# A change to a kernel

A Trainium2 kernel in raw Bass. Each change is traced through the code before it is run; then its result is given, and at the end why.

## The inputs

The reference program's inputs, by name, type and shape:

~~~text
L0_attn_a_X_embed: float32 [8, 512, 256]
L0_attn_a_Wq: float32 [256, 256]
L0_attn_a_bq: float32 [256]
L0_attn_a_Wk: float32 [256, 256]
L0_attn_a_bk: float32 [256]
L0_attn_a_Wv: float32 [256, 256]
L0_attn_a_bv: float32 [256]
L0_attn_a_Wo: float32 [256, 256]
L0_attn_a_bo: float32 [256]
L0_attn_b_W_qkv: float32 [256, 768]
L0_attn_b_b_qkv: float32 [768]
L0_attn_b_W_out: float32 [256, 256]
L0_attn_b_b_out: float32 [256]
L0_attn_b_rel_bias: float32 [513, 16]
L0_ffn_Wg: float32 [256, 8]
L0_ffn_Ws1: float32 [256, 512]
L0_ffn_Ws3: float32 [256, 512]
L0_ffn_Ws2: float32 [512, 256]
L0_ffn_We1: float32 [8, 256, 512]
L0_ffn_We3: float32 [8, 256, 512]
L0_ffn_We2: float32 [8, 512, 256]
~~~

## The kernel

This version passes the check below. Parts that the changes do not touch are left out, as marked.

~~~python
import concourse.bass as bass
from concourse import mybir
from contextlib import ExitStack
F32 = mybir.dt.float32
F32R = mybir.dt.float32r
ALU = mybir.AluOpType
ACT = mybir.ActivationFunctionType
AX = mybir.AxisListType
P = 128
D = 256
KD = D // P
HEADS = 16
DH = D // HEADS
T = 4096
TILES = T // P
EPS = 1e-5
def wait(eng, sem, value):
    if not isinstance(value, int) or value > 0:
        eng.wait_ge(sem, value)
def wait_apart(eng, sem, value):
# ... lines 21 to 28 stand in the diff
    G = 4
    EXT_COPIES = P // TILES
    SCALE = 1.0 / D
    We1, We3, We2 = experts
# ... lines 33 to 44 stand in the diff
        ident = sb("ident", [P, P])
        ident_r = sb("ident_r", [P, P], F32R)
        w_qkv = sb("w_qkv", [P, KD, 3 * D])
        w_o = sb("w_o", [P, KD, D])
# ... lines 49 to 54 stand in the diff
        rstd = sb("rstd", [P, 2])
        xn = sb("xn", [P, 2, D])
        xn_T = sb("xn_T", [P, 2, KD, P])
        qk = sb("qk", [P, 2, 2 * D])
        v_t = sb("v_t", [P, 2, D])
        parts = sb("parts", [P, 2, HEADS, 8, DH])
        qk_T = sb("qk_T", [P, 2, HT, HEADS, R], F32R)
        k_T = sb("k_T", [P, 2, HT, HEADS * R], F32R)
# ... lines 63 to 67 left out
        rs_t = sb("rs_t", [P, 2, HEADS])
# ... lines 69 to 74 left out
        S = [pb(f"s{i}") for i in range(4)]
        M = [pb(f"m{i}") for i in range(3)]
        RS = pb("rs")
# ... lines 78 to 80 left out
        w_high_ready = sem("w_high_ready")
        w_low_ready = sem("w_low_ready")
        split_stored = [sem(f"split_stored{p}") for p in range(2)]
        blank = sb("blank", [P, ROW])
# ... lines 85 to 90 stand in the diff
        ident_ready = sem("ident_ready")
        x_loaded = [sem(f"x_loaded{p}") for p in range(2)]
        stats_done = sem("stats_done")
        mv_done = sem("mv_done")
        pool_step = sem("pool_step")
        xn_ready = sem("xn_ready")
# ... lines 97 to 100 left out
        qk_ready = sem("qk_ready")
        v_ready = sem("v_ready")
        v_stored = [sem(f"v_stored{p}") for p in range(2)]
        hi_ready = sem("hi_ready")
        parts_ready = sem("parts_ready")
        t_ps = sem("t_ps")
        t_by_act = sem("t_by_act")
        t_by_dve = sem("t_by_dve")
        k_T_moved = [sem(f"k_T_moved{n}") for n in range(4)]
        s_done = sem("s_done")
        k_T_padded = sem("k_T_padded")
# ... lines 112 to 125 left out
        block = ctx.enter_context(nc.Block())
# ... lines 127 to 132 left out
        def has(i, back):
            return not isinstance(i, int) or i >= back
# ... lines 135 to 143 left out
        def _(sp):
            def load_x(j, p, h):
                tile = j % TILES if isinstance(j, int) else sp.snap(j % TILES, min_val=0, max_val=TILES - 1)
                wait(sp, xn_ready, j - 1)
                sp.dma_start(x_t[:, p, :], x_in[bass.ts(tile, P), :]).then_inc(x_loaded[p], 16)
            def store_v(j, p, h):
                wait(sp, v_ready, j + 1)
                sp.dma_start(v_d[bass.ts(j, P), :], v_t[:, p, :]).then_inc(v_stored[p], 16)
            def move_k(j, p, n):
                wait(sp, t_by_dve if n % 2 else t_by_act, 2 * j + 1 + n // 2)
                if n == 0:
                    wait(sp, s_done, 16 * (j - 1))
                sp.dma_start(k_T[0:64, p, :, n * P:(n + 1) * P].bitcast(F32),
                             qk_T[64:P, p, :, 4 * n:4 * n + 4, :].rearrange("p e c r -> p e (c r)").bitcast(F32))\
                    .then_inc(k_T_moved[n], 16)
            def post_loads(j, p, h):
# ... lines 160 to 165 left out
                sp.dma_start(v_p[:, p, :], v_d[bass.ts(j, P), :]).then_inc(post_loaded[p], 16)
                sp.dma_start(x_p[:, p, :], x_in[bass.ts(j, P), :]).then_inc(post_loaded[p], 16)
                wait(sp, rs_stored, 16 * (j + 1))
                sp.dma_start(rs_t[:, p, :], rs_d.rearrange("e (r c) -> (e r) c", c=HEADS)[bass.ts(j, P), :])\
                    .then_inc(post_loaded[p], 16)
            def store_y(j, p, h):
                wait(sp, y_ready, j + 1)
                sp.dma_start(x_out[bass.ts(j, P), :], y_t[:, p, :]).then_inc(y_stored[p], 16)
            def load_raw(j, p, h):
                fixed = isinstance(j, int)
# ... lines 176 to 180 left out
            def store_split(j, p, h):
                wait_apart(sp, w_low_ready, j + 1)
                sp.dma_start(up_d[bass.ts(h, P), :, p * WU:(p + 1) * WU], w_split[:, p, :, 0:WU].bitcast(F32))\
# ... lines 184 to 206 stand in the diff
                if has(i, 1):
                    post_loads(i - 1, 1 - p, h - 1 + p)
                if has(i, 2):
                    store_y(i - 2, p, h - 1)
                for n in range(4):
                    move_k(i + 1, 1 - p, n)
                load_raw(i + 1, 1 - p, h + p)
# ... lines 214 to 219 stand in the diff
            run(sp, step)
            post_loads(TILES - 1, 1, TILES // 2 - 1)
            store_y(TILES - 2, 0, TILES // 2 - 1)
            store_y(TILES - 1, 1, TILES // 2 - 1)
            sp.wait_ge(blanks_filled, 16 * len(token_rows))
# ... lines 225 to 227 left out
            for p in range(2):
                sp.wait_ge(split_stored[p], 2 * 16 * (TILES // 2))
                sp.wait_ge(y_stored[p], 16 * (TILES // 2))
# ... lines 231 to 252 stand in the diff
                                        ALU.subtract, ALU.mult).then_inc(xn_ready, 1)
            def split(j, p, h):
                wait(pool, qk_ready, j + 1)
                wait_apart(pool, t_ps, 4 * (j - 1))
                for m, hi, lo in ((0, slice(0, 2), slice(2, 4)), (1, slice(4, 8, 2), slice(5, 8, 2))):
                    src = qk[:, p, m * D:(m + 1) * D].rearrange("p (c x) -> p c x", x=DH).unsqueeze(1)\
                        .broadcast_to([P, 2, HEADS, DH])
                    nc.gpsimd.tensor_scalar(parts[:, p, :, hi, :].rearrange("p c a x -> p a c x").bitcast(F32R), src,
                                            1.0, None, ALU.mult)\
                        .then_inc(hi_ready, 1)
                for m, hi, lo in ((0, slice(0, 2), slice(2, 4)), (1, slice(4, 8, 2), slice(5, 8, 2))):
                    src = qk[:, p, m * D:(m + 1) * D].rearrange("p (c x) -> p c x", x=DH).unsqueeze(1)\
                        .broadcast_to([P, 2, HEADS, DH])
                    wait(pool, hi_ready, 2 * j + 1 + m)
                    nc.gpsimd.tensor_tensor(parts[:, p, :, lo, :].rearrange("p c a x -> p a c x").bitcast(F32R), src,
                                            parts[:, p, :, hi, :].rearrange("p c a x -> p a c x"), ALU.subtract).then_inc(parts_ready, 1)
            def weigh(j, p, h):
# ... lines 270 to 273 left out
                nc.gpsimd.tensor_tensor(o_t[:, p, :].rearrange("p (c x) -> p c x", x=DH),
                                        v_p[:, p, :].rearrange("p (c x) -> p c x", x=DH),
                                        rs_t[:, p, :].unsqueeze(2).broadcast_to([P, HEADS, DH]),
                                        ALU.mult).then_inc(out_ready, 1)
            def split_weights(j, p, h):
                wait(pool, raw_loaded[p], 32 * (h + 1))
                wait_apart(pool, split_stored[p], 32 * h)
                nc.gpsimd.tensor_copy(w_split[:, p, 0, :], w_raw[:, p, :]).then_inc(w_high_ready, 1)
# ... lines 282 to 293 stand in the diff
                normalise(i + 3, 1 - p, h + 1 + p)
                split(i + 2, p, h + 1)
                split_weights(i, p, h)
            run(pool, step)
# ... lines 298 to 303 stand in the diff
        def _(act):
            def copy_xn_T(j, p, h):
                wait(act, xt_ps, j + 1)
                wait(act, v_ps, j - 1)
                nc.scalar.activation(xn_T[:, p, :, :], M[XT_BANK][:, 0:D].rearrange("p (k t) -> p k t", k=KD),
                                     ACT.Copy).then_inc(xn_T_ready, 1)
            def copy_t(j, p, n):
                wait(act, t_ps, 4 * j + n + 1)
                wait(act, s_done, 16 * (j - 1))
                wait(act, k_T_moved[n], 16 * (j - 1))
                nc.scalar.activation(t_out(p, n), M[T_BANK[n]][:].rearrange("p (c e r) -> p c e r", c=4, e=HT), ACT.Copy)\
                    .then_inc(t_by_act, 1)
            def exp(i, p, g, e):
# ... lines 317 to 321 left out
                nc.scalar.activation(e_t[:, g, e, :], S[e][:], ACT.Exp, bias=shift,
                                     scale=-1.0, accum_out=den[:, g, e:e + 1]).then_inc(exp_done, 1)
            def copy_rs(j):
                wait(act, rs_done, 4 * (j + 1))
                wait(act, rs_stored, 16 * j)
                nc.scalar.activation(rs_sb[:].rearrange("p (r c) -> p r c", c=HEADS),
                                     RS[:].rearrange("p (c r) -> p r c", c=HEADS), ACT.Copy).then_inc(rs_copied, 1)
            def copy_o_T(j):
                wait(act, ot_ps, j + 1)
# ... lines 331 to 338 stand in the diff
                for s in range(16):
                    exp(i, p, s // 4, s % 4)
                    if s == ACT_OT and has(i, 2):
                        copy_o_T(i - 2)
                    if s == ACT_RS and has(i, 1):
# ... lines 344 to 346 left out
                    if s in ACT_T:
                        copy_t(i + 1, 1 - p, ACT_T[s])
# ... lines 349 to 352 left out
        @block.vector
        def _(dve):
            def statistics(j, p):
                wait(dve, x_loaded[p], 16 * (j // 2 + 1) if isinstance(j, int) else 8 * (j - p) + 16)
                wait(dve, mv_done, j)
                nc.vector.bn_stats(stats[:], x_t[:, p, :]).then_inc(stats_done, 1)
                wait(dve, stats_done, j + 1)
                wait_apart(dve, xn_ready, j - 1)
                nc.vector.bn_aggr(mean_var[:, p, :], stats[:]).then_inc(mv_done, 1)
            def add_qk(j, p):
                wait(dve, qk_ps, j + 1)
                wait(dve, parts_ready, 2 * (j - 1))
                nc.vector.tensor_tensor(qk[:, p, :], M[QK_BANK][:], b_qkv[:, 0:2 * D], ALU.add).then_inc(qk_ready, 1)
            def add_v(j, p):
                wait(dve, v_ps, j + 1)
                wait(dve, v_stored[p], 16 * (j // 2) if isinstance(j, int) else 8 * (j - p))
                nc.vector.tensor_tensor(v_t[:, p, :], M[V_BANK][:, 0:D], b_qkv[:, 2 * D:3 * D], ALU.add)\
                    .then_inc(v_ready, 1)
            def copy_t(j, p, n):
                wait(dve, t_ps, 4 * j + n + 1)
                wait(dve, s_done, 16 * (j - 1))
                wait(dve, k_T_moved[n], 16 * (j - 1))
                nc.vector.tensor_copy(t_out(p, n), M[T_BANK[n]][:].rearrange("p (c e r) -> p c e r", c=4, e=HT))\
                    .then_inc(t_by_dve, 1)
            def maximum(i, g, e):
                wait(dve, s_done, 16 * i + 4 * g + e + 1)
                nc.vector.tensor_reduce(neg_max[:, 4 * (g % 2) + e:4 * (g % 2) + e + 1], S[e][:], AX.X, ALU.min)\
                    .then_inc(max_done, 1)
            def invert(group, gp):
                wait(dve, exp_done, 4 * (group + 1))
                nc.vector.reciprocal(inv[:, gp, :], den[:, gp, :]).then_inc(inv_done, 1)
            def add_residual(j, p):
                wait(dve, wo_ps, j + 1)
# ... lines 386 to 406 stand in the diff
                    if s in DVE_INV and has(4 * i, -DVE_INV[s]):
                        invert(4 * i + DVE_INV[s], DVE_INV[s] % 4)
                    if s == DVE_Y and has(i, 2):
                        add_residual(i - 2, p)
                    if s in DVE_T:
                        copy_t(i + 1, 1 - p, DVE_T[s])
                    if s == DVE_STATS:
                        statistics(i + 3, 1 - p)
# ... lines 415 to 422 left out
        @block.tensor
        def _(pe):
            def transpose_x(j, p):
                wait(pe, xn_ready, j + 1)
                wait(pe, y_ready, j - 3)
                wait(pe, xn_T_ready, j)
                for k in range(KD):
                    last = nc.tensor.transpose(M[XT_BANK][:, k * P:(k + 1) * P], xn[:, p, k * P:(k + 1) * P], ident[:])
                last.then_inc(xt_ps, 1)
# ... lines 432 to 445 stand in the diff
                                            start=k == 0, stop=k == KD - 1)
# ... lines 447 to 457 stand in the diff
                    wait(pe, xn_T_ready, j + 2)
                for c in range(4):
                    last = nc.tensor.transpose(M[T_BANK[n]][:, c * P:(c + 1) * P].bitcast(F32R),
                                               parts[:, p, 4 * n + c, :, :].rearrange("p a x -> p (a x)")
                                               .bitcast(F32R), ident_r[:])
                last.then_inc(t_ps, 1)
# ... lines 464 to 475 stand in the diff
                last.then_inc(rs_done, 1)
            def transpose_o(j, p):
                wait(pe, out_ready, j + 1)
                if isinstance(j, int) and j >= TILES - 2:
                    wait(pe, t_by_dve, 2 * (TILES + 1))
# ... lines 481 to 484 left out
            def output(j, p):
                wait(pe, o_T_ready, j + 1)
                for k in range(KD):
# ... lines 488 to 504 stand in the diff
                        wait(pe, t_by_act, 2 * (i + 1))
                        wait(pe, t_by_dve, 2 * (i + 1))
                    if s % 4 == 0:
                        wait(pe, k_T_moved[s // 4], 16 * (i + 1))
                    scores(i, p, s // 4, s % 4)
                    if s in PE_R and has(4 * i, -PE_R[s]):
                        g = PE_R[s] % 4
                        row_sums(i, 4 * i + PE_R[s], g)
                    if s == PE_OT and has(i, 2):
                        transpose_o(i - 2, p)
                    if s == PE_WO and has(i, 2):
# ... lines 516 to 520 left out
                    if s in PE_QK:
                        project_qk(i + 2, p, PE_QK.index(s))
                    if s == PE_V:
                        project_v(i + 2, p)
# ... lines 525 to 531 left out
    nc.clear_and_free_semaphores(sems)
    nc.all_engine_barrier()
MAX_REL = 256
SEQ = 512
# ... lines 536 to 596 stand in the diff
        def sb(name, shape, dt=F32):
            return ctx.enter_context(nc.sbuf_tensor("ab_" + name, shape, dt))
        def pb(name):
            return ctx.enter_context(nc.psum_tensor("ab_" + name, [P, 512], F32))
        sems = []
        def sem(name):
            sems.append(nc.alloc_semaphore("ab_" + name))
            return sems[-1]
# ... lines 605 to 609 left out
        b_qkv = sb("b_qkv", [P, 3 * D])
        b_o = sb("b_o", [P, D])
        minus_half = sb("minus_half", [P, 1])
        toep = sb("toep", [P, HEADS, TOEP])
        x_t = sb("x_t", [P, 2, D])
        stats = sb("stats", [P, 6])
        mean_var = sb("mean_var", [P, 2, 2])
        rstd = sb("rstd", [P, 2])
        xn = sb("xn", [P, 2, D])
        xn_T = sb("xn_T", [P, 2, KD, P])
        qk = sb("qk", [P, 2 * D])
        parts = sb("parts", [P, 2, HEADS, 4, DH])
        q_T = sb("q_T", [P, HEADS // 2, SEQ], F32R)
        q_apart = sb("q_apart", [P, 2, HEADS, P], F32R)
        k_T = sb("k_T", [P, 2, HEADS // 2, SEQ], F32R)
# ... lines 625 to 634 left out
        S = [pb(f"s{i}") for i in range(3)]
# ... lines 636 to 638 left out
        w_loaded = sem("w_loaded")
        toep_loaded = [sem(f"toep_loaded{q}") for q in range(4)]
        wq_scaled = sem("wq_scaled")
        ident_zeroed = sem("ident_zeroed")
# ... lines 643 to 649 left out
        pool_step = sem("pool_step")
        xn_ready = sem("xn_ready")
# ... lines 652 to 655 left out
        qk_ready = sem("qk_ready")
        v_ready = sem("v_ready")
        hi_ready = sem("hi_ready")
        parts_ready = sem("parts_ready")
        t_ps = sem("t_ps")
        t_by_act = sem("t_by_act")
        t_by_dve = sem("t_by_dve")
# ... lines 663 to 681 left out
        block = ctx.enter_context(nc.Block())
# ... lines 683 to 690 left out
        def has(i, back):
            return not isinstance(i, int) or i >= back
# ... lines 693 to 721 left out
        def _(sp):
            def load_x(j, k):
                tile = j % N if isinstance(j, int) else sp.snap(j % N, min_val=0, max_val=N - 1)
                wait(sp, xn_ready, j - 1)
                sp.dma_start(x_t[:, k % 2, :], x_in[bass.ts(tile, P), :]).then_inc(x_loaded[k % 2], 16)
            def move_q(j, k):
                wait_apart(sp, t_by_act, 3 * j + 1)
                wait_apart(sp, t_by_dve, j + 1)
                wait_apart(sp, s_done, 16 * (j - 1))
                at = k % IB * P
                for lo in (0, 64):
                    sp.dma_start(q_apart[lo:lo + 64, k % 2, lo // 64:HEADS:2, :].bitcast(F32),
                                 q_T[lo:lo + 64, :, at:at + P].bitcast(F32)).then_inc(q_moved[k % 2], 16)
            def load_xp(i, k):
                wait(sp, y_ready, i - 1)
                sp.dma_start(x_p[:, k % 2, :], x_in[bass.ts(i, P), :]).then_inc(xp_loaded[k % 2], 16)
            def store_y(j, k):
                wait(sp, y_ready, j + 1)
                sp.dma_start(x_out[bass.ts(j, P), :], y_t[:, k % 2, :]).then_inc(y_stored[k % 2], 16)
            sp.dma_start(w_qkv[:], W_qkv.rearrange("(k p) n -> p k n", p=P)).then_inc(w_loaded, 16)
            sp.dma_start(b_qkv[:], b_qkv_d.partition_broadcast(P)).then_inc(w_loaded, 16)
            sp.dma_start(w_o[:], W_out.rearrange("(k p) n -> p k n", p=P)).then_inc(w_loaded, 16)
            sp.dma_start(b_o[:], b_out.partition_broadcast(P)).then_inc(w_loaded, 16)
# ... lines 745 to 769 left out
        def _(pool):
            unity = o_t[:, 0, 0:P]
            nc.gpsimd.memset(unity, 0.0).then_inc(ident_zeroed, 1)
            nc.gpsimd.memset(minus_half[:], -0.5).then_inc(ident_zeroed, 1)
            nc.gpsimd.memset(v_t[:], 0.0).then_inc(v_cleared, 1)
            pool.wait_ge(ident_zeroed, 2)
            nc.gpsimd.affine_select(out=unity, in_=unity, compare_op=ALU.not_equal, fill=1.0, base=0,
                                    pattern=[[-1, P]], channel_multiplier=1).then_inc(ident_ready, 1)
# ... lines 778 to 780 left out
            nc.gpsimd.memset(v_t[:].rearrange("p b i h w -> p (b i h) w")[:, :, DH:DH + 1], 1.0).then_inc(v_ones, 1)
            def normalise(j, k):
                p = k % 2
                wait_apart(pool, mv_done, j + 1)
                nc.gpsimd.tensor_scalar(rstd[:, p:p + 1], mean_var[:, p, 1:2], EPS, None, ALU.add)\
                    .then_inc(pool_step, 1)
                wait(pool, pool_step, 2 * j + 1)
                nc.gpsimd.tensor_tensor(rstd[:, p:p + 1], rstd[:, p:p + 1], minus_half[:], ALU.pow)\
                    .then_inc(pool_step, 1)
                wait(pool, pool_step, 2 * j + 2)
                wait_apart(pool, xt_ps, j - 1)
                nc.gpsimd.tensor_scalar(xn[:, p, :], x_t[:, p, :], mean_var[:, p, 0:1], rstd[:, p:p + 1],
                                        ALU.subtract, ALU.mult).then_inc(xn_ready, 1)
            def split(j):
                wait(pool, qk_ready, j + 1)
                wait_apart(pool, t_ps, 4 * (j - 1) if in_prologue(j) else 4 * j)
                for m in range(2):
                    nc.gpsimd.tensor_scalar(high_part(j, m).bitcast(F32R), unsplit(j, m), 1.0, None, ALU.mult)\
                        .then_inc(hi_ready, 1)
                if not in_prologue(j):
                    for m in range(2):
                        wait(pool, hi_ready, 2 * j + 1 + m)
                        nc.gpsimd.tensor_tensor(low_part(j, m).bitcast(F32R), unsplit(j, m), high_part(j, m),
                                                ALU.subtract).then_inc(parts_ready, 1)
# ... lines 805 to 821 left out
        def t_out(n, k):
            at, pairs = k % IB * P, slice(n % 2 * 4, n % 2 * 4 + 4)
# ... lines 824 to 838 left out
        def _(act):
# ... lines 840 to 844 left out
            def copy_t(j, k, n):
                wait(act, t_ps, 4 * j + n + 1)
                wait(act, s_done, t_out_free(j, k, n))
                nc.scalar.activation(t_out(n, k), psum_heads(M[T_BANK[n]][:]), ACT.Copy).then_inc(t_by_act, 1)
# ... lines 849 to 898 left out
        def _(dve):
            def statistics(j, k):
                wait(dve, x_loaded[k % 2], own(j, k))
                wait(dve, mv_done, j)
                nc.vector.bn_stats(stats[:], x_t[:, k % 2, :]).then_inc(stats_done, 1)
                wait(dve, stats_done, j + 1)
                wait_apart(dve, xn_ready, j - 1)
                nc.vector.bn_aggr(mean_var[:, k % 2, :], stats[:]).then_inc(mv_done, 1)
# ... lines 907 to 917 left out
            def copy_t(j, k, n):
                wait(dve, t_ps, 4 * j + n + 1)
                wait(dve, s_done, t_out_free(j, k, n))
                nc.vector.tensor_copy(t_out(n, k), psum_heads(M[T_BANK[n]][:])).then_inc(t_by_dve, 1)
            def add_bias(i, k, s):
                n = 16 * i + s
                at = SEQ - P - k % IB * P
# ... lines 925 to 1000 left out
        def _(pe):
# ... lines 1002 to 1012 left out
            def project_qk(j, k):
                wait(pe, xn_T_ready, j + 1)
                if in_prologue(j):
                    wait(pe, qk_ready, j)
                else:
                    wait(pe, t_by_act, 3 * j - 1)
                for c in range(KD):
                    last = nc.tensor.matmul(QK(j), xn_T[:, k % 2, c, :], w_qkv[:, c, 0:2 * D],
                                            start=c == 0, stop=c == KD - 1)
                last.then_inc(qk_ps, 1)
            def project_v(j, k):
                if in_prologue(j):
                    wait(pe, v_ready, j)
                else:
                    wait(pe, t_by_act, 3 * j)
                wait(pe, y_ready, j - AHEAD - 2)
                for c in range(KD):
                    last = nc.tensor.matmul(V(j), xn_T[:, k % 2, c, :], w_qkv[:, c, 2 * D:3 * D],
                                            start=c == 0, stop=c == KD - 1)
                last.then_inc(v_ps, 1)
# ... lines 1033 to 1154 left out
E = 8
TOP = 2
FF = 512
# ... lines 1158 to 1161 left out
GT = 2
PAIRS = TILES // GT
STEPS = PAIRS * KF
PAIR = GT * P
# ... lines 1166 to 1168 left out
ROW = D + TOP + 1
SLOTS = 4
SLOT_W = KD * 2 * 2 * FF + KF * 2 * D
PASSES = ((0, 0), (0, 1), (1, 0))
def up_weights(k, part, col):
    at = (k * 2 + part) * 2 * FF + col
    return slice(at, at + FF)
def up_block(k, part, col):
    at = (k * 2 + part) * 2 * FF + col
    return slice(at, at + P)
def down_weights(k, part):
    at = KD * 2 * 2 * FF + (k * 2 + part) * D
    return slice(at, at + D)
def build_ffn(nc, tag, x_in, Wg, Ws1, Ws3, Ws2, up_d, down_d, x_out, rows_d):
    with ExitStack() as ctx:
        def sb(name, shape, dt=F32):
            return ctx.enter_context(nc.sbuf_tensor(tag + name, shape, dt))
        def sem(name):
            return ctx.enter_context(nc.semaphore(tag + name))
        RX, RL = 8, 4
# ... lines 1189 to 1191 left out
        minus_half = sb("minus_half", [P, 2])
# ... lines 1193 to 1201 left out
        mean_var = sb("mean_var", [P, RX, GT, 2])
        rstd = sb("rstd", [P, RX, GT])
# ... lines 1204 to 1219 left out
        before = sb("before", [P, E, E])
# ... lines 1221 to 1252 left out
        x_t = late[:, 0:4 * ROW].rearrange("p (r n) -> p r n", r=4)
# ... lines 1254 to 1285 left out
        pool_step = sem("pool_step")
        shift_ready = sem("shift_ready")
        xn_ready = sem("xn_ready")
# ... lines 1289 to 1309 left out
        w_loaded = [sem(f"w_loaded{i}") for i in range(SLOTS)]
# ... lines 1311 to 1332 left out
        block = ctx.enter_context(nc.Block())
# ... lines 1334 to 1418 left out
        def _(pool):
# ... lines 1420 to 1423 left out
            nc.gpsimd.affine_select(out=ident[:], in_=ident[:], compare_op=ALU.not_equal, fill=1.0, base=0,
                                    pattern=[[-1, P]], channel_multiplier=1).then_inc(consts_ready, 1)
            nc.gpsimd.affine_select(out=fold[:], in_=fold[:], compare_op=ALU.not_equal, fill=1.0, base=0,
                                    pattern=[[-1, E]], channel_multiplier=1).then_inc(consts_ready, 1)
            pool.wait_ge(consts_ready, 5)
            nc.gpsimd.affine_select(out=fold[:], in_=fold[:], compare_op=ALU.not_equal, fill=1.0, base=-E,
                                    pattern=[[-1, E]], channel_multiplier=1).then_inc(consts_ready, 1)
# ... lines 1431 to 1457 left out
            def distances():
                pool.wait_ge(s_low_ready, 2 * KF)
                for h in range(2):
                    nc.gpsimd.iota(apart_i[:, h, 0:TILES * E], pattern=[[E, TILES], [1, E]], base=-P * h,
                                   channel_multiplier=-1).then_inc(earlier_step, 1)
                    nc.gpsimd.iota(apart_i[:, h, TILES * E:NW], pattern=[[1, E]], base=E * P,
                                   channel_multiplier=-1).then_inc(earlier_step, 1)
# ... lines 1465 to 1471 left out
            def triangles():
# ... lines 1473 to 1476 left out
                nc.gpsimd.affine_select(out=below[:], in_=below[:], compare_op=ALU.is_gt, fill=0.0, base=0,
                                        pattern=[[1, P]], channel_multiplier=-1).then_inc(route_consts, 1)
                nc.gpsimd.affine_select(out=before[:], in_=before[:], compare_op=ALU.is_gt, fill=0.0, base=0,
                                        pattern=[[1, E], [-1, E]], channel_multiplier=0).then_inc(route_consts, 1)
# ... lines 1481 to 1543 left out
        def _(act):
            def normalise(u):
                r = u % RX
                wait(act, shift_ready, u + 1)
                for i in range(GT):
                    last = nc.scalar.activation(xn_all[:, GT * u + i, 0:D], xn_all[:, GT * u + i, 0:D], ACT.Identity,
                                                bias=shift[:, r, i:i + 1], scale=rstd[:, r, i:i + 1])
                last.then_inc(xn_ready, 1)
# ... lines 1552 to 1626 left out
        def _(dve):
# ... lines 1628 to 1894 left out
        def _(pe):
            def transpose_tokens(u):
                wait(pe, xn_ready, u + 1)
# ... lines 1898 to 2071 left out
def build_network(nc, x, a_w, b_w, f_w, out):
    def dram(name, shape):
        return nc.dram_tensor(name, shape, F32).ap()
    x1, x2, x3 = [dram(name, (T + P, D)) for name in ("after_a", "after_f1", "after_b")]
    v_d = dram("a_values", (T + 2 * P, D))
    rs_d = dram("a_row_sums", (TILES * 4, SEQ))
    token_rows = [dram("token_rows" + n, (T + P, ROW)) for n in "12"]
    ext_d = dram("bias_rows", (HEADS, P * EXT))
    up_d = dram("experts_up", (E * D, 2, 2 * FF))
# ... lines 2081 to 2091 stand in the diff
A_NAMES = ["L0_attn_a_" + n for n in ("Wq", "bq", "Wk", "bk", "Wv", "bv", "Wo", "bo")]
B_NAMES = ["L0_attn_b_" + n for n in ("W_qkv", "b_qkv", "W_out", "b_out", "rel_bias")]
F_NAMES = ["L0_ffn_" + n for n in ("Wg", "Ws1", "Ws3", "Ws2", "We1", "We3", "We2")]
def kernel(**inputs):
# ... lines 2096 to 2103 left out
    aps = {name: nc.dram_tensor(name, a.shape, mybir.dt.from_np(a.dtype), kind="ExternalInput").ap()
# ... lines 2105 to 2110 left out
~~~

## The check

Each version is built for the chip and then run in the instruction-level simulator with its race detector on. The run must end, and the outputs must be finite and agree with the reference within bounds. A version can fail by a data race, a semaphore race, a deadlock, NaN or inf, wrong values, a read of memory that it has not written, or a refusal by the build. The simulator fills memory that was never written with NaN and refuses most reads of bytes that still belong to an earlier tile.

## Change 1, to the kernel above

~~~diff
--- before.py
+++ after.py
@@ -21,8 +21,8 @@
     wait(eng, sem, value)
     if not isinstance(value, int):
         eng.nop(nofuse=True)
-def build_attention_a(nc, x_in, Wq, bq, Wk, bk, Wv, bv, Wo, bo, x_out, v_d, rs_d, token_rows, ext_sb, ext_d,
-                      experts, up_d, down_d, sems_so_far):
+def build_attention_a(nc, x_in, Wq, bq, Wk, bk, Wv, bv, Wo, bo, x_out, v_d, rs_d, token_rows, rel_bias, ext_d,
+                      experts, up_d, down_d):
     HT = 4
     R = P // HT
     L = R * HEADS
@@ -33,12 +33,14 @@
     UP_ROWS = [w.rearrange("e d f -> (e d) f") for w in (We1, We3)]
     DOWN_ROWS = We2.rearrange("e f d -> (e f) d")
     WU, WD = FF, D
+    NR = 2 * MAX_REL + 1
+    LO = EXT // 2 - MAX_REL
     with ExitStack() as ctx:
         def sb(name, shape, dt=F32):
             return ctx.enter_context(nc.sbuf_tensor("aa_" + name, shape, dt))
         def pb(name):
             return ctx.enter_context(nc.psum_tensor("aa_" + name, [P, 512], F32))
-        sems = list(sems_so_far)
+        sems = []
         def sem(name):
             sems.append(nc.alloc_semaphore("aa_" + name))
             return sems[-1]
@@ -49,6 +51,11 @@
         b_qkv = sb("b_qkv", [P, 3 * D])
         b_o = sb("b_o", [P, D])
         minus_half = sb("minus_half", [P, 1])
+        ext_sb = sb("ext_sb", [HEADS, EXT])
+        r_t = sb("r_t", [P, NR // P, HEADS])
+        r_last = sb("r_last", [1, HEADS])
+        minus_flip = sb("minus_flip", [P, P])
+        minus_one = sb("minus_one", [1, 1])
         x_t = sb("x_t", [P, 2, D])
         stats = sb("stats", [P, 6])
         mean_var = sb("mean_var", [P, 2, 2])
@@ -85,6 +92,14 @@
         blank_ready = sem("blank_ready")
         blanks_filled = sem("blanks_filled")
         ext_stored = sem("ext_stored")
+        r_loaded = sem("r_loaded")
+        flip_zeroed = sem("flip_zeroed")
+        flip_ready = sem("flip_ready")
+        flip_ps = sem("flip_ps")
+        mid_ready = sem("mid_ready")
+        ext_ready = sem("ext_ready")
+        wqk_loaded = sem("wqk_loaded")
+        wv_loaded = sem("wv_loaded")
         w_loaded = sem("w_loaded")
         wq_scaled = sem("wq_scaled")
         ident_zeroed = sem("ident_zeroed")
@@ -184,23 +199,27 @@
                     .then_inc(split_stored[p], 16)
                 sp.dma_start(down_d[bass.ts(j, P), :, :], w_split[:, p, :, WU:WU + WD].bitcast(F32))\
                     .then_inc(split_stored[p], 16)
-            for w, part in ((Wq, 0), (Wk, 1), (Wv, 2)):
+            def load_weight(w, b, part, loaded):
                 sp.dma_start(w_qkv[:, :, part * D:(part + 1) * D], w.rearrange("(k p) n -> p k n", p=P))\
-                    .then_inc(w_loaded, 16)
-            for b, part in ((bq, 0), (bk, 1), (bv, 2)):
-                sp.dma_start(b_qkv[:, part * D:(part + 1) * D], b.partition_broadcast(P)).then_inc(w_loaded, 16)
+                    .then_inc(loaded, 16)
+                sp.dma_start(b_qkv[:, part * D:(part + 1) * D], b.partition_broadcast(P)).then_inc(loaded, 16)
+            load_x(0, 0, 0)
+            load_x(1, 1, 0)
+            load_weight(Wq, bq, 0, wqk_loaded)
+            load_weight(Wk, bk, 1, wqk_loaded)
+            load_weight(Wv, bv, 2, wv_loaded)
+            load_x(2, 0, 1)
             sp.dma_start(w_o[:], Wo.rearrange("(k p) n -> p k n", p=P)).then_inc(w_loaded, 16)
             sp.dma_start(b_o[:], bo.partition_broadcast(P)).then_inc(w_loaded, 16)
-            load_x(0, 0, 0)
-            load_x(1, 1, 0)
-            load_x(2, 0, 1)
+            sp.dma_start(r_t[:], rel_bias[0:NR - 1, :].rearrange("(a p) h -> p a h", p=P)).then_inc(r_loaded, 16)
+            sp.dma_start(r_last[:], rel_bias[NR - 1:NR, :]).then_inc(r_loaded, 16)
+            for n in range(4):
+                move_k(0, 0, n)
+            store_v(0, 0, 0)
+            store_v(1, 1, 0)
             sp.wait_ge(blank_ready, 1)
             for rows_d in token_rows:
                 sp.dma_start(rows_d[T:T + P, :], blank[:]).then_inc(blanks_filled, 16)
-            store_v(0, 0, 0)
-            store_v(1, 1, 0)
-            for n in range(4):
-                move_k(0, 0, n)
             load_raw(0, 0, 0)
             def step(i, p, h):
                 load_x(i + 3, 1 - p, h + 1 + p)
@@ -214,6 +233,8 @@
                 if has(i, 1):
                     store_split(i - 1, 1 - p, h - 1 + p)
                 store_v(i + 2, p, h + 1)
+                if not has(i, 1):
+                    sp.wait_ge(ext_ready, 2)
                 sp.dma_start(ext_d.rearrange("h (p w) -> h p w", p=P)[:, bass.ts(i, EXT_COPIES), :],
                              ext_sb[:].unsqueeze(1).broadcast_to([HEADS, EXT_COPIES, ext_sb.shape[1]]))\
                     .then_inc(ext_stored, 16)
@@ -231,22 +252,22 @@
                 sp.wait_ge(v_stored[p], 16 * (TILES // 2 + 1))
         @block.gpsimd
         def _(pool):
-            nc.gpsimd.memset(blank[:], 0.0).then_inc(blank_ready, 1)
+            nc.gpsimd.memset(minus_half[:], -0.5).then_inc(ident_zeroed, 1)
             nc.gpsimd.memset(ident[:], 0.0).then_inc(ident_zeroed, 1)
-            pool.wait_ge(ident_zeroed, 1)
+            pool.wait_ge(ident_zeroed, 2)
             nc.gpsimd.affine_select(out=ident[:], in_=ident[:], compare_op=ALU.not_equal, fill=1.0, base=0,
                                     pattern=[[-1, P]], channel_multiplier=1).then_inc(ident_ready, 1)
             pool.wait_ge(ident_ready, 1)
             nc.gpsimd.tensor_copy(ident_r[:], ident[:]).then_inc(ident_ready, 1)
-            nc.gpsimd.memset(minus_half[:], -0.5).then_inc(ident_zeroed, 1)
-            pool.wait_ge(ident_zeroed, 2)
-            def normalise(j, p, h):
+            def root(j, p):
                 wait_apart(pool, mv_done, j + 1)
                 nc.gpsimd.tensor_scalar(rstd[:, p:p + 1], mean_var[:, p, 1:2], EPS, None, ALU.add)\
                     .then_inc(pool_step, 1)
                 wait(pool, pool_step, 2 * j + 1)
                 nc.gpsimd.tensor_tensor(rstd[:, p:p + 1], rstd[:, p:p + 1], minus_half[:], ALU.pow)\
                     .then_inc(pool_step, 1)
+            def normalise(j, p, h):
+                root(j, p)
                 wait(pool, pool_step, 2 * j + 2)
                 wait_apart(pool, xt_ps, j - 1)
                 nc.gpsimd.tensor_scalar(xn[:, p, :], x_t[:, p, :], mean_var[:, p, 0:1], rstd[:, p:p + 1],
@@ -282,12 +303,23 @@
                 wait_apart(pool, w_high_ready, j + 1)
                 nc.gpsimd.tensor_tensor(w_split[:, p, 1, :], w_raw[:, p, :], w_split[:, p, 0, :].bitcast(F32),
                                         ALU.subtract).then_inc(w_low_ready, 1)
-            pool.wait_ge(w_loaded, 8 * 16)
-            normalise(0, 0, 0)
-            normalise(1, 1, 0)
-            split(0, 0, 0)
+            root(0, 0)
+            root(1, 1)
+            pool.wait_ge(pool_step, 4)
+            nc.gpsimd.memset(k_T[64:P, :, :, :].rearrange("p b e c -> p (b e c)").bitcast(F32), 0.0)\
+                .then_inc(k_T_padded, 1)
+            pool.wait_ge(k_T_padded, 1)
+            nc.gpsimd.memset(minus_flip[:], 0.0).then_inc(flip_zeroed, 1)
+            nc.gpsimd.memset(minus_one[:], -1.0).then_inc(flip_ready, 1)
+            pool.wait_ge(flip_zeroed, 1)
+            nc.gpsimd.affine_select(out=minus_flip[:], in_=minus_flip[:], compare_op=ALU.not_equal, fill=-1.0,
+                                    base=-(P - 1), pattern=[[1, P]], channel_multiplier=1).then_inc(flip_ready, 1)
+            nc.gpsimd.memset(blank[:], 0.0).then_inc(blank_ready, 1)
+            pool.wait_ge(xn_ready, 2)
             normalise(2, 0, 1)
+            pool.wait_ge(parts_ready, 2)
             split(1, 1, 0)
+            pool.wait_ge(w_loaded, 2 * 16)
             def step(i, p, h):
                 if has(i, 1):
                     weigh(i - 1, 1 - p, h - 1 + p)
@@ -298,6 +330,9 @@
             weigh(TILES - 1, 1, TILES // 2 - 1)
         def t_out(p, n):
             return qk_T[:, p, :, 4 * n:4 * n + 4, :].rearrange("p e c r -> p c e r")
+        def both(a, p, m):
+            return a[:, p, m * D:(m + 1) * D].rearrange("p (c x) -> p c x", x=DH).unsqueeze(1)\
+                .broadcast_to([P, 2, HEADS, DH])
         T_BANK = [0, 2, 0, 1]
         XT_BANK, QK_BANK, V_BANK, OT_BANK, WO_BANK = 1, 2, 0, 1, 1
         @block.scalar
@@ -331,8 +366,15 @@
                 wait(act, wo_ps, j)
                 nc.scalar.activation(o_T[:], M[OT_BANK][:, 0:D].rearrange("p (k t) -> p k t", k=KD), ACT.Copy)\
                     .then_inc(o_T_ready, 1)
+            def first_high(m):
+                hi = slice(0, 2) if m == 0 else slice(4, 8, 2)
+                act.wait_ge(qk_ready, 1)
+                nc.scalar.activation(parts[:, 0, :, hi, :].rearrange("p c a x -> p a c x").bitcast(F32R),
+                                     both(qk, 0, m), ACT.Copy).then_inc(hi_ready, 1)
             copy_xn_T(0, 0, 0)
             copy_xn_T(1, 1, 0)
+            first_high(0)
+            first_high(1)
             copy_t(0, 0, 0)
             copy_t(0, 0, 2)
             def step(i, p, h):
@@ -386,21 +428,42 @@
                 wait(dve, xb_ready, j + 1)
                 wait(dve, y_stored[p], 16 * (j // 2) if isinstance(j, int) else 8 * (j - p))
                 nc.vector.tensor_tensor(y_t[:, p, :], M[WO_BANK][:, 0:D], xb[:, p, :], ALU.add).then_inc(y_ready, 1)
-            nc.vector.memset(k_T[64:P, :, :, :].rearrange("p b e c -> p (b e c)").bitcast(F32), 0.0)\
-                .then_inc(k_T_padded, 1)
-            dve.wait_ge(w_loaded, 8 * 16)
+            def first_normal(j):
+                dve.wait_ge(pool_step, 2 * j + 2)
+                nc.vector.tensor_scalar(xn[:, j, :], x_t[:, j, :], mean_var[:, j, 0:1], rstd[:, j:j + 1],
+                                        ALU.subtract, ALU.mult).then_inc(xn_ready, 1)
+            def first_low(m):
+                hi, lo = ((slice(0, 2), slice(2, 4)), (slice(4, 8, 2), slice(5, 8, 2)))[m]
+                dve.wait_ge(hi_ready, m + 1)
+                nc.vector.tensor_tensor(parts[:, 0, :, lo, :].rearrange("p c a x -> p a c x").bitcast(F32R),
+                                        both(qk, 0, m), parts[:, 0, :, hi, :].rearrange("p c a x -> p a c x"),
+                                        ALU.subtract).then_inc(parts_ready, 1)
+            statistics(0, 0)
+            statistics(1, 1)
+            first_normal(0)
+            first_normal(1)
+            dve.wait_ge(wqk_loaded, 4 * 16)
             nc.vector.tensor_scalar(w_qkv[:, :, 0:D], w_qkv[:, :, 0:D], -SCALE, None, ALU.mult).then_inc(wq_scaled, 1)
             nc.vector.tensor_scalar(b_qkv[:, 0:D], b_qkv[:, 0:D], -SCALE, None, ALU.mult).then_inc(wq_scaled, 1)
             dve.wait_ge(wq_scaled, 2)
-            statistics(0, 0)
-            statistics(1, 1)
             add_qk(0, 0)
+            first_low(0)
+            first_low(1)
+            dve.wait_ge(wv_loaded, 2 * 16)
             add_v(0, 0)
+            copy_t(0, 0, 1)
+            copy_t(0, 0, 3)
             statistics(2, 0)
             add_qk(1, 1)
             add_v(1, 1)
-            copy_t(0, 0, 1)
-            copy_t(0, 0, 3)
+            dve.wait_ge(flip_ps, 1)
+            nc.vector.tensor_copy(ext_sb[:, LO + 1:LO + NR], RS[0:HEADS, 0:NR - 1]).then_inc(mid_ready, 1)
+            nc.vector.tensor_copy(ext_sb[:, 0:LO + 1], S[3][0:HEADS, 0:1].broadcast_to([HEADS, LO + 1]))\
+                .then_inc(ext_ready, 1)
+            dve.wait_ge(mid_ready, 1)
+            nc.vector.tensor_copy(ext_sb[:, LO + NR:EXT],
+                                  ext_sb[:, LO + NR - 1:LO + NR].broadcast_to([HEADS, EXT - LO - NR]))\
+                .then_inc(ext_ready, 1)
             def step(i, p, h):
                 for s in range(16):
                     maximum(i, s // 4, s % 4)
@@ -432,14 +495,14 @@
             def project_qk(j, p, k):
                 if k == 0:
                     wait(pe, xn_T_ready, j + 1)
-                    wait(pe, t_by_dve, 2 * (j - 1) + 1 if not isinstance(j, int) or j >= 2 else 0)
+                    wait(pe, t_by_dve, 2 * (j - 1) + 1)
                     wait(pe, qk_ready, j)
                 product = nc.tensor.matmul(M[QK_BANK][:], xn_T[:, p, k, :], w_qkv[:, k, 0:2 * D],
                                            start=k == 0, stop=k == KD - 1)
                 if k == KD - 1:
                     product.then_inc(qk_ps, 1)
             def project_v(j, p):
-                wait(pe, t_by_act, 2 * j if not isinstance(j, int) or j >= 2 else 0)
+                wait(pe, t_by_act, 2 * j)
                 wait(pe, v_ready, j)
                 for k in range(KD):
                     last = nc.tensor.matmul(M[V_BANK][:, 0:D], xn_T[:, p, k, :], w_qkv[:, k, 2 * D:3 * D],
@@ -447,11 +510,10 @@
                 last.then_inc(v_ps, 1)
             def transpose_parts(j, p, n):
                 wait(pe, parts_ready, 2 * (j + 1))
-                start = isinstance(j, int) and j == 0
                 if n == 0:
-                    wait(pe, v_ready, j + 1 + start)
+                    wait(pe, v_ready, j + 1)
                 elif n == 1:
-                    wait(pe, qk_ready, j + 1 + start)
+                    wait(pe, qk_ready, j + 1)
                 elif n == 2:
                     wait(pe, t_by_act, 2 * j + 1)
                 else:
@@ -464,12 +526,16 @@
             def scores(i, p, g, e):
                 n = 16 * i + 4 * g + e
                 wait(pe, exp_done, n - 3)
+                if isinstance(n, int) and n == 3:
+                    wait(pe, ext_ready, 2)
                 nc.tensor.matmul(S[e][:], k_T[:, p, e, g * P:(g + 1) * P],
                                  qk_T[:, p, e, :, :].rearrange("p c r -> p (c r)"), start=True, stop=True).then_inc(s_done, 1)
             def row_sums(i, group, g):
                 wait(pe, inv_done, group + 1)
                 if g == 0:
                     wait(pe, rs_copied, i)
+                if isinstance(group, int) and group == 0:
+                    wait(pe, mid_ready, 1)
                 for e in range(4):
                     last = nc.tensor.matmul(RS[e * R:(e + 1) * R, :], inv[:, g, e:e + 1].broadcast_to([P, R]),
                                             e_t[:, g, e, :], start=g == 0, stop=g == 3)
@@ -488,17 +554,29 @@
                     last = nc.tensor.matmul(M[WO_BANK][:, 0:D], o_T[:, k, :], w_o[:, k, :],
                                             start=k == 0, stop=k == KD - 1)
                 last.then_inc(wo_ps, 1)
+            def bias_rows():
+                pe.wait_ge(r_loaded, 2 * 16)
+                pe.wait_ge(flip_ready, 2)
+                for a in range(NR // P):
+                    at = (NR // P - 1 - a) * P
+                    nc.tensor.matmul(RS[0:HEADS, at:at + P], r_t[:, a, :], minus_flip[:], start=True, stop=True)
+                nc.tensor.matmul(S[3][0:HEADS, 0:1], r_last[:], minus_one[:], start=True, stop=True)\
+                    .then_inc(flip_ps, 1)
             pe.wait_ge(ident_ready, 2)
-            pe.wait_ge(wq_scaled, 2)
-            pe.wait_ge(k_T_padded, 1)
             transpose_x(0, 0)
             transpose_x(1, 1)
-            for j in range(2):
-                for k in range(KD):
-                    project_qk(j, j, k)
-                project_v(j, j)
+            pe.wait_ge(wq_scaled, 2)
+            for k in range(KD):
+                project_qk(0, 0, k)
+            pe.wait_ge(wv_loaded, 2 * 16)
+            project_v(0, 0)
             for n in range(4):
                 transpose_parts(0, 0, n)
+            for k in range(KD):
+                project_qk(1, 1, k)
+            project_v(1, 1)
+            bias_rows()
+            pe.wait_ge(k_T_padded, 1)
             def step(i, p, h):
                 for s in range(16):
                     if s == 0:
@@ -536,61 +614,6 @@
 IB = SEQ // P
 EXT = SEQ + P - 1 + SEQ - P
 TOEP = 2 * SEQ - P
-def build_bias_rows(nc, rel_bias, ext_sb):
-    NR = 2 * MAX_REL + 1
-    LO = EXT // 2 - MAX_REL
-    with ExitStack() as ctx:
-        def sb(name, shape):
-            return ctx.enter_context(nc.sbuf_tensor("rb_" + name, shape, F32))
-        sems = []
-        def sem(name):
-            sems.append(nc.alloc_semaphore("rb_" + name))
-            return sems[-1]
-        r_t = sb("r_t", [P, NR // P, HEADS])
-        r_last = sb("r_last", [1, HEADS])
-        minus_flip = sb("minus_flip", [P, P])
-        minus_one = sb("minus_one", [1, 1])
-        flipped = ctx.enter_context(nc.psum_tensor("rb_flipped", [P, 512], F32))
-        last_ps = ctx.enter_context(nc.psum_tensor("rb_last_ps", [P, 512], F32))
-        loaded = sem("loaded")
-        zeroed = sem("zeroed")
-        flip_ready = sem("flip_ready")
-        flip_ps = sem("flip_ps")
-        mid_ready = sem("mid_ready")
-        ext_ready = sem("ext_ready")
-        block = ctx.enter_context(nc.Block())
-        @block.sync
-        def _(sp):
-            sp.dma_start(r_t[:], rel_bias[0:NR - 1, :].rearrange("(a p) h -> p a h", p=P)).then_inc(loaded, 16)
-            sp.dma_start(r_last[:], rel_bias[NR - 1:NR, :]).then_inc(loaded, 16)
-            sp.wait_ge(ext_ready, 2)
-        @block.gpsimd
-        def _(pool):
-            nc.gpsimd.memset(minus_flip[:], 0.0).then_inc(zeroed, 1)
-            nc.gpsimd.memset(minus_one[:], -1.0).then_inc(flip_ready, 1)
-            pool.wait_ge(zeroed, 1)
-            nc.gpsimd.affine_select(out=minus_flip[:], in_=minus_flip[:], compare_op=ALU.not_equal, fill=-1.0,
-                                    base=-(P - 1), pattern=[[1, P]], channel_multiplier=1).then_inc(flip_ready, 1)
-        @block.tensor
-        def _(pe):
-            pe.wait_ge(loaded, 32)
-            pe.wait_ge(flip_ready, 2)
-            for a in range(NR // P):
-                at = (NR // P - 1 - a) * P
-                nc.tensor.matmul(flipped[0:HEADS, at:at + P], r_t[:, a, :], minus_flip[:], start=True, stop=True)
-            nc.tensor.matmul(last_ps[0:HEADS, 0:1], r_last[:], minus_one[:], start=True, stop=True)\
-                .then_inc(flip_ps, 1)
-        @block.vector
-        def _(dve):
-            dve.wait_ge(flip_ps, 1)
-            nc.vector.tensor_copy(ext_sb[:, LO + 1:LO + NR], flipped[0:HEADS, 0:NR - 1]).then_inc(mid_ready, 1)
-            nc.vector.tensor_copy(ext_sb[:, 0:LO + 1], last_ps[0:HEADS, 0:1].broadcast_to([HEADS, LO + 1]))\
-                .then_inc(ext_ready, 1)
-            dve.wait_ge(mid_ready, 1)
-            nc.vector.tensor_copy(ext_sb[:, LO + NR:EXT],
-                                  ext_sb[:, LO + NR - 1:LO + NR].broadcast_to([HEADS, EXT - LO - NR]))\
-                .then_inc(ext_ready, 1)
-    return sems
 def build_attention_b(nc, x_in, W_qkv, b_qkv_d, W_out, b_out, x_out, ext_d):
     N = TILES
     with ExitStack() as ctx:
@@ -2081,11 +2104,8 @@
     down_d = dram("experts_down", (E * FF, 2, D))
     Wq, bq, Wk, bk, Wv, bv, Wo, bo = a_w
     W_qkv, b_qkv, W_out, b_out, rel_bias = b_w
-    with ExitStack() as ctx:
-        ext_sb = ctx.enter_context(nc.sbuf_tensor("ext_sb", [HEADS, EXT], F32))
-        sems_so_far = build_bias_rows(nc, rel_bias, ext_sb)
-        build_attention_a(nc, x, Wq, bq, Wk, bk, Wv, bv, Wo, bo, x1, v_d, rs_d, token_rows, ext_sb, ext_d,
-                          f_w[4:7], up_d, down_d, sems_so_far)
+    build_attention_a(nc, x, Wq, bq, Wk, bk, Wv, bv, Wo, bo, x1, v_d, rs_d, token_rows, rel_bias, ext_d,
+                      f_w[4:7], up_d, down_d)
     build_ffn(nc, "f1_", x1, *f_w[0:4], up_d, down_d, x2, token_rows[0])
     build_attention_b(nc, x2, W_qkv, b_qkv, W_out, b_out, x3, ext_d)
     build_ffn(nc, "f2_", x3, *f_w[0:4], up_d, down_d, out, token_rows[1])
~~~

### Trace

1. Hunks in order.
 - Signature: `rel_bias` replaces `ext_sb` and `sems_so_far`; `NR`, `LO` are added; `sems = []`.
 - New SBUF: `ext_sb`, `r_t`, `r_last`, `minus_flip`, `minus_one`. New semaphores: `r_loaded`, `flip_zeroed`, `flip_ready`, `flip_ps`, `mid_ready`, `ext_ready`, `wqk_loaded`, `wv_loaded`.
 - SP: x loads 0 and 1 come first, weights are split over three semaphores, bias loads are added, `move_k(0,..)` goes before `store_v` and the blanks; step 0 waits `ext_ready`.
 - Pool: `root` is split from `normalise`; it takes over the `k_T` memset and flip constants, and loses normalise(0), normalise(1) and split(0).
 - ACT: `first_high` writes `parts[:,0]`. DVE: `first_normal`, `first_low`, the bias copies, a new order.
 - PE: the waits in `project_qk`, `project_v`, `transpose_parts` lose their special cases; `bias_rows` uses RS and S[3]; new waits in `scores` and `row_sums`.
 - `build_bias_rows` goes away; the call changes.

2. Space and names. `ext_sb` was already live around this builder. The growth is 256 + 64 + 512 + 4 bytes per partition before padding, which is small; the total cannot be formed. PSUM stays at 4 + 3 + 1 = 8 banks. Six old semaphores were carried in `sems_so_far`; eight new ones replace them. `EXT`, `MAX_REL` are module globals, read when the function is called. `both` is defined before the scalar block.

3. Weights. Does any consumer read before its load? `load_weight` gives `wqk_loaded` 4 × 16 and `wv_loaded` 2 × 16. DVE waits 64 before scaling; PE waits `wq_scaled` 2, so Wq and Wk are both covered. `add_qk(0,0)` reads `b_qkv[:, 0:512]` after the same wait and after `wq_scaled`. DVE and PE each wait `wv_loaded` 32 before `add_v` and `project_v`. `w_loaded` now totals 32, and pool waits `2 * 16` before its steps; `output` on PE follows `o_T_ready`, then `ot_ps`, then `out_ready`, which pool raises after that wait. Covered.

4. Normalisation of tiles 0 and 1. Pool: root(0) waits `mv_done` 1, raises `pool_step` to 1, waits 1, raises to 2; root(1) raises 3, waits 3, raises 4. DVE `first_normal(0)` waits 2. Could root(1)'s first operation satisfy that 2 before the pow of root(0) ends? The Trainium skill's GPSIMD page says each core starts N+1 only after its share of N, and an instruction completes only when all eight cores are done, so N+1 cannot complete before N. The unchanged `split` relies on the same kind of order: two `hi_ready` increments are issued and then 2j+1 is awaited. The count is sound.
 `minus_half` is covered by `pool.wait_ge(ident_zeroed, 2)`. `mean_var` written by DVE reaches DVE's read through `mv_done` and `pool_step`. The rstd columns are distinct.

5. `xn_ready` has two incrementing engines. DVE gives 1 and 2; pool gives 3 only after `pool.wait_ge(xn_ready, 2)`. The same wait protects `rstd[:,0]` from normalise(2)'s overwrite. `statistics(2,0)` waits `xn_ready` 1 before overwriting `mean_var[:,0]`, and `load_x(2,0,1)` waits 1 before overwriting `x_t[:,0]`. normalise(2) also waits `xt_ps` 1 for `xn[:,0]`. Ordered.

6. `hi_ready` and `parts_ready`. ACT waits `qk_ready` 1 and raises `hi_ready` to 1, 2. DVE `first_low(m)` waits m+1 and raises `parts_ready` to 1, 2. Pool waits `parts_ready` 2 before split(1,1,0), whose own waits are `hi_ready` 3 and 4. So no pool increment can meet an early wait. The DVE reread of its own `qk` follows `hi_ready`, hence `qk_ready`. `add_qk(2,0)` waits `parts_ready` 2, after both readers.

7. Operands of these new instructions. `both` is [128, 2, 16, 16] with a zero step; the output has three free dimensions. The skill names `s3s3d3_tt` as three 3-D patterns, and three free dimensions are what the pool version used for the same operation. SBUF inputs all start at partition 0, so DVE's different-quadrant hang does not arise. ACT Copy into F32R is a form that `copy_t` already has. Whether ACT rounds exactly as pool did matters little, because the low part subtracts the stored high part; it remains a small numeric risk for tile 0.

8. PSUM order in the PE prologue.
 - transpose_x(0) and (1) share M[1]; the second waits `xn_T_ready` 1.
 - project_qk(0) writes M[2] with waits -1 and 0, skipped; project_v(0) writes M[0].
 - transpose_parts(0): n=0 in M[0] waits `v_ready` 1; n=1 in M[2] waits `qk_ready` 1; n=2 in M[0] waits `t_by_act` 1; n=3 in M[1] waits `xn_T_ready` 2, after ACT's second read.
 - project_qk(1) waits `t_by_dve` 1, the copy of M[2]; project_v(1) waits `t_by_act` 2, both copies of M[0].
 The old `+ start` existed because tile 1 was projected before the transposes; now only tile 0 is. For j=1 in step 0 the waits are 2 and 2, and for a middle j they are j+1 as before. The removed special cases agree with the new order.

9. Bias rows. NR = 513, four matmuls at columns 384, 256, 128, 0 of RS, each its own group on disjoint columns. `start` clears bits, not data, so earlier columns survive. One write goes to S[3][0:16, 0:1]. `flip_ps` sits on the last matmul, and the skill says matmuls complete in program order. DVE waits `flip_ps` 1 and reads RS and S[3].
 EXT = 1023, LO = 255: 256..767 comes from RS, 0..255 from S[3], 768..1022 from column 767 after `mid_ready` 1. The whole row is written; SP waits `ext_ready` 2 before its first read.

10. Can PE overwrite those banks early? S[3] is first rewritten at n = 3, where `scores` waits `ext_ready` 2. RS is first rewritten in group 0, where `row_sums` waits `mid_ready` 1. Both need integer i in early steps. `has` returns True for any non-integer, so the passing code needs i = 0 and 1 as integers for its `has(i, 2)` guards; `run` itself is left out. Closed as far as the printed lines go.

11. `k_T` padding. Pool memsets `k_T[64:P]`; SP writes `k_T[0:64]`, disjoint. PE waits `k_T_padded` 1 before any scores.

12. Deadlock. SP issues x 0 and 1, all q/k/v weights, then waits `xn_ready` 1 (DVE, pool and those x loads only), then loads tile 2, w_o, b_o and the bias, and only then blocks in move_k. `t_by_dve` 2 needs copy_t(0,0,3), which needs parts from ACT and DVE, no later SP work. DVE's statistics(2,0) needs load_x(2), already issued. `flip_ps` needs `r_loaded` 32, issued before move_k, and `flip_ready` 2, which pool reaches after `pool_step` 4. store_v(1) needs add_v(1), which precedes DVE's `flip_ps` wait. Pool's normalise(2) needs statistics(2), after copy_t(0,0,3), without pool. `blank_ready` precedes pool's `xn_ready` wait. PE at n=3 waits for DVE, whose copies need only bias_rows, earlier on PE. No cycle.

13. Last steps. Final SP totals keep their form: `v_stored` still receives one extra store per buffer, and `store_y`, `split_stored` are unchanged. The final transposes' `t_by_dve` value still counts two per tile.

14. Weighing. No fault stands. The riskiest new access is the bias use of S[3] and RS beside the first scores and row sums; `wait(pe, ext_ready, 2)` and `wait(pe, mid_ready, 1)` close it. The shared `xn_ready` and `hi_ready` counts close by pool's waits on `xn_ready` 2 and `parts_ready` 2. The residual risk lies in the left-out lines and the SBUF total. The forecast is a pass.

Verdict before the run: it passes the check (chance of passing: 85 in 100).

### Result

The version passed the check. It also gave the right result on a Trainium2 chip.

## Why change 1 passed

A near version failed with a semaphore race:

~~~text
SemaphoreRace: PE (I-1395) waits for semaphore $116 aa_w_loaded >= 32, which can be met by SP (I-58) (incremented it to 16), SP (I-59) (incremented it to 32) and also by SP (I-62) (incremented it to 48), SP (I-63) (incremented it to 64): on hardware the wait may pass after either.
~~~

From that version to this one:

~~~diff
--- before.py
+++ after.py
@@ -100,4 +100,5 @@
         ext_ready = sem("ext_ready")
         wqk_loaded = sem("wqk_loaded")
+        wv_loaded = sem("wv_loaded")
         w_loaded = sem("w_loaded")
         wq_scaled = sem("wq_scaled")
@@ -207,5 +208,5 @@
             load_weight(Wq, bq, 0, wqk_loaded)
             load_weight(Wk, bk, 1, wqk_loaded)
-            load_weight(Wv, bv, 2, w_loaded)
+            load_weight(Wv, bv, 2, wv_loaded)
             load_x(2, 0, 1)
             sp.dma_start(w_o[:], Wo.rearrange("(k p) n -> p k n", p=P)).then_inc(w_loaded, 16)
@@ -319,5 +320,5 @@
             pool.wait_ge(parts_ready, 2)
             split(1, 1, 0)
-            pool.wait_ge(w_loaded, 4 * 16)
+            pool.wait_ge(w_loaded, 2 * 16)
             def step(i, p, h):
                 if has(i, 1):
@@ -449,5 +450,5 @@
             first_low(0)
             first_low(1)
-            dve.wait_ge(w_loaded, 2 * 16)
+            dve.wait_ge(wv_loaded, 2 * 16)
             add_v(0, 0)
             copy_t(0, 0, 1)
@@ -568,5 +569,5 @@
             for k in range(KD):
                 project_qk(0, 0, k)
-            pe.wait_ge(w_loaded, 2 * 16)
+            pe.wait_ge(wv_loaded, 2 * 16)
             project_v(0, 0)
             for n in range(4):
~~~

A place where this reordering can break is the early wait for the V weights. `project_v(0, 0)` and `add_v(0, 0)` must start after Wv and bv land, without waiting for Wo and bo.

In the near version `load_weight(Wv, bv, 2, w_loaded)` shared a semaphore with the two later loads `w_o` and `b_o`. PE's `pe.wait_ge(w_loaded, 2 * 16)` asked for 32 out of an eventual 64. The message lists SP I-58 and I-59 bringing it to 16 and 32, and I-62 and I-63 bringing it to 48 and 64. They are likely Wv, bv, `w_o` and `b_o`, in issue order.

The rule is in the message and in the DMA page of the Trainium skill: two DMAs in flight on one semaphore can fill a count with partial engine completions. So 32 can be reached before Wv or bv has fully landed. DVE's `dve.wait_ge(w_loaded, 2 * 16)` had the same fault; the message names only PE.

Here `wv_loaded` gets exactly two increments of 16, and both waits ask for 32, its full total. `wqk_loaded` is awaited at 64 of 64. `w_loaded` keeps only `w_o` and `b_o`, so pool's `2 * 16` is again the total.

The trace in hindsight. The forecast was right. Step 3 decided it: it counts 4 × 16, 2 × 16 and 32 against the waits 64, 32 and 32, all full totals. It does not state why a partial total can race, which is the rule the near version broke.

Step 4 holds: each core starts N+1 only after its share of N, and N+1 completes only when all eight cores are done, so N+1 cannot complete before N.

Step 10 rested partly on the left-out `run`, needing integer i in the early steps; the simulator pass settles that there. The pass also settles the space doubt of steps 2 and 14 for the build, and the rounding doubt of step 7 within the check's bounds.

To carry over. When weight loads are split so that consumers can start early, check that each wait asks for the full total of its DMA semaphore, or that each later DMA on it is issued only after that wait, or only after the DMAs that the wait counts have completed. A partial count can be filled by the later loads.
